# A change to a kernel

A Trainium2 kernel in raw Bass. Each change is traced through the code before it is run; then its result is given, and at the end why.

## The inputs

From the reference program:

~~~python
kernel_name = 'mk_seq_preln_d2_jaxref_r4_506c82'
~~~

The reference program's inputs, by name, type and shape:

~~~text
L0_attn_x: float32 [1, 4096, 256]
L0_attn_ln1_w: float32 [4, 256]
L0_attn_ln1_b: float32 [4, 256]
L0_attn_attn_w: float32 [4, 256, 768]
L0_attn_attn_b: float32 [4, 768]
L0_attn_aproj_w: float32 [4, 256, 256]
L0_attn_aproj_b: float32 [4, 256]
L0_attn_ln2_w: float32 [4, 256]
L0_attn_ln2_b: float32 [4, 256]
L0_attn_fc_w: float32 [4, 256, 1024]
L0_attn_fc_b: float32 [4, 1024]
L0_attn_mproj_w: float32 [4, 1024, 256]
L0_attn_mproj_b: float32 [4, 256]
L0_ffn_router_w: float32 [256, 8]
L0_ffn_router_b: float32 [8]
L0_ffn_expert_w: float32 [8, 256, 256]
L0_ffn_expert_b: float32 [8, 256]
L1_attn_u_w: float32 [512, 256]
L1_attn_u_b: float32 [512]
L1_attn_v_w: float32 [512, 256]
L1_attn_v_b: float32 [512]
L1_attn_o_w: float32 [256, 512]
L1_attn_o_b: float32 [256]
L1_attn_t_zero: float32 [8, 1]
L1_attn_t_pos: float32 [8, 511]
L1_ffn_Wr: float32 [256, 8]
L1_ffn_br: float32 [8]
L1_ffn_ln_g: float32 [256]
L1_ffn_ln_b: float32 [256]
L1_ffn_W1: float32 [8, 256, 1024]
L1_ffn_b1: float32 [8, 1024]
L1_ffn_W2: float32 [8, 1024, 256]
L1_ffn_b2: float32 [8, 256]
~~~

## The kernel

This version passes the check below. Parts that the changes do not touch are left out, as marked.

~~~python
from contextlib import ExitStack
import concourse.bass as bass
from concourse import mybir
F32 = mybir.dt.float32
ALU = mybir.AluOpType
ACT = mybir.ActivationFunctionType
AX_X = mybir.AxisListType.X
P = 128
S = 4096
E = 256
EH = E // P
L = 4
H = 16
HD = E // H
QW = 3 * HD
CT = 4
CW = CT * P
NC = S // CW
NT = S // P
NG = L * NC
F = 4 * E
FC = F // P
NX = 8
D1 = 512
MC = D1 // P
XW = 2 * EH * F
# ... lines 27 to 32 stand in the diff
TURN = 0.15915494309189535
ROUND = 12582912.0
TWO_PI = 6.2831845
def shape_constants():
    import numpy as np
    h = np.arange(H)
    base = np.zeros((H, H))
    for k in range(H // 2 + 1):
        g = np.sqrt(1 / H) if k in (0, H // 2) else np.sqrt(2 / H)
        base[:, k] = g * np.cos(2 * np.pi * h * k / H)
        if 0 < k < H // 2:
            base[:, H // 2 + k] = g * np.sin(2 * np.pi * h * k / H)
    one = np.float32
    k = np.fft.fftfreq(H).astype(one)[[*range(H // 2 + 1), *range(1, H // 2)]]
    ks = np.fft.fftfreq(S).astype(one)[:, None, None]
    km = np.sqrt(ks ** 2 + k[None, :, None] ** 2 + k[None, None, :] ** 2 + one(1e-10))
    filt = np.cos(np.arctan(np.log(km + one(1e-10)).astype(np.float64))).reshape(S, E)
    lam = np.arange(S, dtype=one) / one(S)
    t = np.arange(S, dtype=one) * one(0.1)
# ... lines 52 to 54 left out
    return {
        "c_heads": np.kron(base, base).astype(one),
        "c_filter": np.ascontiguousarray(scale.reshape(P, EH, S)).astype(one),
        "c_low": np.triu(np.ones((P, P)), 1).astype(one),
        "c_slot": np.arange(SLOTS).astype(one),
        "c_token": np.arange(S).reshape(NC, P, CT).transpose(1, 0, 2).reshape(P, NT).astype(one),
        "c_fill": np.tile(np.array([0] * (2 * E + 1) + [S] + [0] * (PAY - 2 * E - 2)), (P, 1)).astype(one),
# ... lines 62 to 64 left out
def attention(nc, d, x, ident, bank, order, filled):
    with ExitStack() as ctx:
        def sb(name, *shape):
            return ctx.enter_context(nc.sbuf_tensor(name, [P, *shape], F32))
        filt = sb("filt", 2, EH, CW)
# ... lines 70 to 73 left out
        mp_w = sb("mp_w", FC, E)
# ... lines 75 to 77 left out
        fc_b = sb("fc_b", FC)
# ... lines 79 to 81 left out
        xt1 = sb("xt1", EH, CW)
        xt2 = sb("xt2", EH, CW)
# ... lines 84 to 86 left out
        whole = sb("whole", 2, 2, H, QW)
# ... lines 88 to 92 left out
        ham_t = sb("ham_t", EH, CW)
        coef = sb("coef", EH, CW)
        hid = sb("hid", FC, CW)
# ... lines 96 to 105 left out
        names = """x_in0 x_rest ident_in heads_in ap_in filt_in0 filt_in1 at_w_in ln1_in at_s_in fc_w_in mp_w_in mp_s_in
            before_in back_pe back_act t1_pe t1_act qkv_pe qkv_act added biased pool_step prep cosd
            ham_step ham_done third_step third_done turn_step whole_done tp_pe tp_act r_pe filt_dve g_pe res1 var1 rs1_pool ln1_done var2 rs2_pool
            ln2_done t2_pe t2_act fc_pe gelu mm_pe res2 pb_done mb_done eps held_pool held_sp zeroed""".split()
        s = {n: ctx.enter_context(nc.semaphore(n)) for n in names}
# ... lines 111 to 137 left out
        block = ctx.enter_context(nc.Block())
        @block.sync
        def _(sp):
            def by_channel(to, name, l, done):
                sp.dma_start(to, d[name][l].rearrange("(k p) -> p k", p=P),
                             allow_slow_non_contiguous=True).then_inc(s[done], 16)
            def matrix(to, name, l, done):
                sp.dma_start(to, d[name][l].rearrange("(k p) n -> p k n", p=P)).then_inc(s[done], 16)
# ... lines 146 to 165 left out
            def load_before(g, parity, start):
# ... lines 167 to 170 left out
                first = qkv[0:1, 0, 1:HW1, :] if start else qkv[P - 1:P, CT * (1 - parity) + CT - 1, 1:HW1, :]
                sp.dma_start(dif[0:1, 0, 0, :, :], first).then_inc(s["before_in"], 16)
            def load_filter(g, c, parity):
                hold(sp, s["filt_dve"], g - 1)
                sp.dma_start(filt[:, parity, :, :], d["c_filter"][:, :, bass.ds(CW * c, CW)]).then_inc(s[f"filt_in{parity}"], 16)
# ... lines 176 to 178 left out
            def layer(l, last):
                for c in range(NC):
                    if c == 3 and not (isinstance(l, int) and l == 0):
                        hold(sp, s["fc_pe"], FC * NC * l)
                        hold(sp, s["gelu"], FC * NC * l)
# ... lines 184 to 194 left out
            for l in range(L):
                sp.dma_start(hid[:, 2 * l:2 * l + 2, 0:E],
# ... lines 197 to 207 left out
        def _(pe):
            def turn(rows_of, done):
                for e in range(EH):
                    for t in range(CT):
                        mm = pe.transpose(bank[e][:, t * P:(t + 1) * P], rows_of[:, t, e * P:(e + 1) * P], ident[:, :])
                mm.then_inc(s[done], 1)
            def compose_back():
                pe.wait_ge(s["heads_in"], 16)
                pe.wait_ge(s["ap_in"], 16 * L)
                for l in range(L):
                    for e in range(EH):
                        for k in range(EH):
                            mm = pe.matmul(bank[2 + l][:, e * E:(e + 1) * E], heads[:, k, e * P:(e + 1) * P],
                                           hid[:, 2 * l + k, 0:E], start=(k == 0), stop=(k == EH - 1))
                mm.then_inc(s["back_pe"], 1)
            def step(n, parity):
# ... lines 224 to 227 left out
                if on(n):
# ... lines 229 to 231 left out
                    for t in range(CT):
                        for j in range(2):
                            if t:
                                after(pe, s["qkv_act"], 8 * n + (2 * t + j - 1))
                            for k in range(EH):
                                mm = pe.matmul(bank[6 + j][:, 0:W2], xt1[:, k, t * P:(t + 1) * P],
                                               at_w[:, k, W2 * j:W2 * j + W2], start=(k == 0), stop=(k == EH - 1))
                            mm.then_inc(s["qkv_pe"], 1)
# ... lines 240 to 243 left out
                if on(n - 2):
# ... lines 245 to 249 left out
                    for e in range(EH):
                        for k in range(EH):
                            mm = pe.matmul(bank[6 + e][:, :], heads[:, k, e * P:(e + 1) * P], ham_t[:, k, :],
                                           start=(k == 0), stop=(k == EH - 1))
                    mm.then_inc(s["r_pe"], 1)
                if on(n - 3):
# ... lines 256 to 258 left out
                    for f in range(FC):
                        if f > 1:
                            after(pe, s["gelu"], FC * (n - 3) + (f - 1))
                        for k in range(EH):
                            mm = pe.matmul(bank[2 + f % 2][:, :], fc_w[:, k, f * P:(f + 1) * P], xt2[:, k, :],
                                           start=(k == 0), stop=(k == EH - 1))
                        mm.then_inc(s["fc_pe"], 1)
# ... lines 266 to 274 left out
                if on(n - 3):
                    after(pe, s["gelu"], FC * (n - 2))
                if on(n - 2):
                    after(pe, s["filt_dve"], n - 1)
                    for b in range(2):
                        for t in range(2):
                            at = (2 * b + t) * P
                            for k in range(EH):
                                mm = pe.matmul(bank[2 + b][:, t * E:(t + 1) * E], coef[:, k, at:at + P],
                                               back_w[:, bass.ds((n - 2) // NC, 1), k, :].rearrange("p l e -> p (l e)"),
                                               start=(k == 0), stop=(k == EH - 1))
                    mm.then_inc(s["g_pe"], 1)
                if on(n - 3):
                    after(pe, s["mp_w_in"], 16 * ((n - 3) // NC + 1))
                    after(pe, s["res2"], n - 3)
                    for b in range(2):
                        for t in range(2):
                            at = (2 * b + t) * P
                            for f in range(FC):
                                mm = pe.matmul(bank[4 + b][:, t * E:(t + 1) * E], hid[:, f, at:at + P],
                                               mp_w[:, f, :], start=(f == 0), stop=(f == FC - 1))
                        mm.then_inc(s["mm_pe"], 1)
# ... lines 297 to 299 left out
        def _(act):
            def turned(ln, to, done):
                for e in range(EH):
                    ins = nc.scalar.activation(to[:, e, :], bank[e][:, :], ACT.Identity,
                                               bias=ln[:, 1, e:e + 1], scale=ln[:, 0, e:e + 1])
                ins.then_inc(s[done], 1)
            def whole_turns(g, b, parity):
                i = 2 * g + b
                a = CT * parity + 2 * b
                to = turns1[:, :, :, :] if b else cosv[:, 0, :, :, :]
# ... lines 310 to 315 left out
                nc.scalar.activation(to, qkv[:, a:a + 2, 1:HW1, :], ACT.Identity, scale=TURN,
                                     bias=quarter[:, 0:1]).then_inc(k, 1)
                act.wait_ge(k, 2 * i + 1)
                nc.scalar.activation(whole[:, b, :, :, :], to, ACT.Identity,
                                     bias=up_to_whole[:, 0:1]).then_inc(k, 1)
                act.wait_ge(k, 2 * i + 2)
                nc.scalar.activation(whole[:, b, :, :, :], whole[:, b, :, :, :], ACT.Identity,
# ... lines 323 to 327 left out
            def step(n, parity):
                if on(n - 2):
                    after(act, s["tp_pe"], n - 1)
                    for e in range(EH):
                        ins = nc.scalar.activation(ham_t[:, e, :], bank[e][:, :], ACT.Copy)
                    ins.then_inc(s["tp_act"], 1)
                if on(n):
                    after(act, s["ham_done"], 2 * (n - 1))
                    for t in range(CT):
                        for j in range(2):
                            after(act, s["qkv_pe"], 8 * n + (2 * t + j + 1))
                            to = qkv[:, CT * parity + t, 1 + 8 * j:9 + 8 * j, :]
                            nc.scalar.activation(to.rearrange("p h w -> p (h w)"), bank[6 + j][:, 0:W2],
                                                 ACT.Copy).then_inc(s["qkv_act"], 1)
# ... lines 342 to 351 left out
                if on(n - 3):
                    for f in range(FC):
                        after(act, s["fc_pe"], FC * (n - 3) + (f + 1))
                        if f == 0:
                            after(act, s["mm_pe"], 2 * (n - 3))
                        nc.scalar.activation(hid[:, f, :], bank[2 + f % 2][:, :], ACT.Gelu,
# ... lines 358 to 366 left out
                if isinstance(n, int) and n == 1:
                    act.wait_ge(s["back_pe"], 1)
                    for l in range(L):
                        ins = nc.scalar.activation(back_w[:, l, :, :].rearrange("p k n -> p (k n)"),
                                                   bank[2 + l][:, :], ACT.Copy)
# ... lines 372 to 375 left out
        def _(pool):
            def minus(o, a, b):
                return nc.gpsimd.tensor_tensor(o, a, b, ALU.subtract)
# ... lines 379 to 382 left out
            def prep(i, b, parity):
# ... lines 384 to 393 left out
                minus(cosv[:, b, :, :, :], turns, whole[:, b, :, :, :]).then_inc(s["prep"], 1)
            def third_part(g, b, parity):
                i = 2 * g + b
                B, C = quaternions(b, parity)[1:]
                to, other = third[:, b, :, :, :], term[:, :, :, :]
# ... lines 399 to 403 left out
                nc.gpsimd.tensor_tensor(to, B[0], C[3], ALU.mult).then_inc(k, 1)
                for j, (p, q, f) in enumerate(((B[2], C[1], ALU.add), (B[3], C[0], ALU.subtract), (None, None, ALU.add))):
                    hold(pool, k, 5 * i + (2 * j + 1))
                    ins = nc.gpsimd.tensor_tensor(to, to, other, f)
# ... lines 408 to 419 left out
            def step(n, parity):
# ... lines 421 to 434 left out
                if on(n):
                    hold(pool, s["at_s_in"], 32 * (n // NC + 1))
                    for t in range(CT):
# ... lines 438 to 440 left out
                        plus(rows_of, rows_of, at_b[:, :]).then_inc(s["added"], 1)
                        hold(pool, s["added"], CT * n + (t + 1))
# ... lines 443 to 460 left out
            for to, v in ((half, -0.5), (quarter, 0.25), (up_to_whole, ROUND), (down_again, -ROUND)):
                nc.gpsimd.memset(to[:, :], v).then_inc(s["zeroed"], 1)
# ... lines 463 to 465 left out
        def _(dve):
# ... lines 467 to 476 left out
            def norm(g, to, mv, rs, done=None):
                for t in range(CT):
                    ins = nc.vector.tensor_scalar(to(t), tile(g, t), mv[:, t, 0:1], rs[:, t:t + 1],
                                                  ALU.subtract, ALU.mult)
# ... lines 481 to 488 left out
            def hamilton(g, b, parity):
# ... lines 490 to 493 left out
                to = ham[:, 2 * b:2 * b + 2, :].rearrange("p t (h d) -> p t h d", h=H)
                t0 = hb[0][:, :, :, :]
                u, v, z, acc, w = [hb[j][:, :, :, :] for j in range(1, 6)]
                mul, add, sub = ALU.mult, ALU.add, ALU.subtract
# ... lines 498 to 517 left out
                op(to, A[0], acc, mul)
# ... lines 519 to 528 left out
                op(to, to, acc, sub, 19)
                op(v, v, u, add, 20)
                op(to, to, z, sub, 22)
                op(v, A[2], v, mul, 23)
                dve.wait_ge(s["ham_step"], base + 26)
                nc.vector.tensor_tensor(to, to, v, sub).then_inc(s["ham_done"], 1)
# ... lines 535 to 557 left out
                        ins = nc.vector.tensor_tensor(
                            coef[:, e, :], bank[6 + e][:, :],
                            filt[:, parity, e, :], ALU.mult)
                    ins.then_inc(s["filt_dve"], 1)
                if on(n + 1):
                    after(dve, s["rs1_pool"], 2 * (n + 2) if first_norm else n + 2 + NC)
                    after(dve, s["t1_pe"], n + 1)
                    after(dve, s["t2_pe"], n - 2)
                    norm(n + 1, lambda t: xn[:, t, :], mv1, rs1, "ln1_done")
                if on(n - 1):
                    hamilton(n - 1, 1, 1 - parity)
                if on(n - 2):
                    after(dve, s["pb_done"], n - 1)
                    after(dve, s["g_pe"], n - 1)
                    add_banks(n - 2, 2, "res1", lambda b: None)
                    stats(n - 2, mv2, "var2")
            steps(dve, step)
def tail(nc, d, out, x, ident, bank, order, filled):
# ... lines 576 to 588 stand in the diff
        w1 = arena[:, 0:NX * XW].rearrange("p (x w) -> p x w", x=NX)[:, :, 0:EH * F].rearrange("p x (k f) -> p x k f", k=EH)
        w2 = arena[:, 0:NX * XW].rearrange("p (x w) -> p x w", x=NX)[:, :, EH * F:].rearrange("p x (f n) -> p x f n", f=FC)
        eb = sb("eb", CT, E)
        ub = sb("ub", MC)
        vb = sb("vb", MC)
        tz = sb("tz", MC)
        ob = sb("ob", E)
        rw = sb("rw", 2, EH, NX)
        rb = sb("rb", 2, NX)
# ... lines 598 to 606 stand in the diff
        ve = sb("ve2", NT)
        sc = [sb(f"sc{i}", NT) for i in range(5)]
        half = sb("half2", 3, NT)
        lg = sb("lg", NT, NX)
        ex = sb("ex", NT, NX)
        pick = sb("pick", NT, NX)
        mg = sb("mg", NT, NX)
        mx = sb("mx", NT)
        gate = sb("gate", NT)
        low = sb("low", P)
        ones = sb("ones", P)
        count = sb("count", NX)
        tiles = sb("tiles", NX)
        ends = [sb("ends0", NX), sb("ends1", NX)]
        owner = sb("owner", SLOTS)
        slot_no = sb("slot_no", SLOTS)
        token = sb("token", NT)
        dest = sb("dest", NT)
        dest_i = ctx.enter_context(nc.sbuf_tensor("dest_i", [P, NT], I32))
# ... lines 626 to 632 stand in the diff
            xs_pe xs_act hr_pe hr_dve ht_pe ht_act y_pe y_dve out0 out1 held3""".split()
        s = {n: ctx.enter_context(nc.semaphore("f_" + n)) for n in names}
# ... lines 635 to 641 stand in the diff
        xn_t = hid[:, 4, 0:EH * P].rearrange("p (k n) -> p k n", k=EH)
        y_b = hid[:, 5, 0:E]
        ge = hid[:, 6, 0:SLOTS * NX].rearrange("p (n x) -> p n x", x=NX)
        b2 = rt[:, :, :, :].rearrange("p a k n -> p (a k n)").rearrange("p (x e) -> p x e", x=NX)
        in_n = [rows[:, 0, b, :] for b in range(2)]
        in_r = [rows[:, b, 2:4, :].rearrange("p t e -> p (t e)")[:, 0:PAY - E] for b in range(2)]
        res = [rows[:, 1, b, :] for b in range(2)]
        tok = [toki[:, b:b + 1] for b in range(2)]
        xc = x[:, :, :].rearrange("p (c t) e -> p c t e", t=CT)
        def after(eng, what, value):
            if not isinstance(value, int) or value > 0:
                eng.wait_ge(what, value)
        def slots(eng, step):
            for n in range(-1, 4):
                step(n, n % 2, n // 2)
            with eng.Fori(2, SLOTS // 2 - 1) as pair:
                for b in range(2):
                    step(2 * pair + b, b, pair)
            for n in range(SLOTS - 2, SLOTS + 1):
                step(n, n % 2, n // 2)
        block = ctx.enter_context(nc.Block())
        def load(eng, e, done):
            eng.dma_start(w1[:, e, :, :], d["L1_ffn_W1"][e].rearrange("(k p) f -> p k f", p=P)).then_inc(s[done], 16)
            eng.dma_start(w2[:, e, :, :], d["L1_ffn_W2"][e].rearrange("(k p) f -> p k f", p=P)).then_inc(s[done], 16)
        @block.sync
        def _(sp):
            for c in range(NC):
                sp.dma_start(x0[:, c], x_in[:, c]).then_inc(s[f"x0_in{c}"], 16)
            for i, (w, b) in enumerate((("L0_ffn_router_w", "L0_ffn_router_b"), ("L1_ffn_Wr", "L1_ffn_br"))):
                sp.dma_start(rw[:, i, :, :], d[w].rearrange("(k p) n -> p k n", p=P)).then_inc(s["rw_in"], 16)
# ... lines 672 to 682 stand in the diff
            heads = d["L1_attn_t_zero"].rearrange("(m h) o -> h (m o)", h=2)
            for h in range(2):
                sp.dma_start(tz[64 * h:64 * h + 64, :], heads[h].partition_broadcast(64), allow_slow_non_contiguous=True).then_inc(s["at_in"], 16)
            sp.dma_start(ob[:, :], d["L1_attn_o_b"].partition_broadcast(P)).then_inc(s["at_in"], 16)
            for i, name in enumerate(("L1_ffn_ln_g", "L1_ffn_ln_b")):
                sp.dma_start(lng[:, i, :], d[name].rearrange("(k p) -> p k", p=P), allow_slow_non_contiguous=True).then_inc(s["e2_in"], 16)
            sp.dma_start(b1[:, :, :], d["L1_ffn_b1"].rearrange("x (f p) -> p x f", p=P), allow_slow_non_contiguous=True).then_inc(s["e2_in"], 16)
            sp.dma_start(low[:, :], d["c_low"]).then_inc(s["const_in"], 16)
            sp.dma_start(slot_no[:, :], d["c_slot"].partition_broadcast(P)).then_inc(s["const_in"], 16)
            sp.dma_start(token[:, :], d["c_token"]).then_inc(s["const_in"], 16)
            sp.wait_ge(s["ex_pe"], NT)
            for e in range(NX // 2):
                if e == 2:
                    sp.wait_ge(s["o_pe"], NC)
                    sp.wait_ge(s["logits"], 2 * NC)
                load(sp, e, "w_in")
                sp.wait_ge(s["w_in"], 32 * (e + 1))
            sp.dma_start(b2, d["L1_ffn_b2"].rearrange("x e -> (x e)").partition_broadcast(P)).then_inc(s["b2_in"], 16)
            def fetch(n, b, first):
                if not first:
# ... lines 703 to 705 left out
                if not first:
                    sp.wait_ge(s["y_dve"], n - 1)
                    sp.sem_inc(s["held3"], 1)
                sp.dma_start(in_r[b], order[bass.ds(P * n, P), E:PAY]).then_inc(s[f"r_in{b}"], 16)
# ... lines 710 to 716 left out
        def _(pe):
            def turn(kind, c, of):
                pe.wait_ge(s["rows_" + kind], c + 1)
                before = {"a": [("a", c)], "b": [("a", NC), ("b", c), ("c", c - 3)],
                          "c": [("b", min(c + 4, NC)), ("c", c)]}[kind]
                for other, count in before:
                    after(pe, s["evac_" + other], count)
                for e in range(EH):
                    for t in range(CT):
                        mm = pe.transpose(bank[e][:, t * P:(t + 1) * P], of(t)[:, e * P:(e + 1) * P], ident[:, :])
                mm.then_inc(s["turned_" + kind], 1)
            def route(i, c, of):
                pe.wait_ge(s["evac_" + "ac"[i]], c + 1)
                for t in range(CT):
                    for k in range(EH):
                        mm = pe.matmul(bank[2 if i == 0 else 5][:, NX * (CT * c + t):NX * (CT * c + t + 1)],
                                       of[:, k, t * P:(t + 1) * P], rw[:, i, k, :], start=(k == 0), stop=(k == EH - 1))
                mm.then_inc(s["logits"], 1)
            def biases():
                pe.wait_ge(s["picked"], 1)
                for c in range(NC):
                    mm = pe.transpose(bank[c // 4][0:NX * CT, P * (c % 4):P * (c % 4 + 1)],
                                      mg[:, CT * c:CT * c + CT, :].rearrange("p t x -> p (t x)"), ident[:, :])
                mm.then_inc(s["mgt_pe"], 1)
                pe.wait_ge(s["mgt_act"], 1)
                for c in range(NC):
                    if c > 2:
                        pe.wait_ge(s["bias_dve"], c - 2)
                    for t in range(CT):
                        mm = pe.matmul(bank[2 + 2 * (c % 3) + t // 2][:, (t % 2) * E:(t % 2 + 1) * E],
                                       mgt[0:NX * CT, P * c:P * c + P], eb[0:NX * CT, t, :], start=True, stop=True)
                    mm.then_inc(s["bias_pe"], 1)
            pe.wait_ge(s["rw_in"], 16 * 5)
# ... lines 750 to 771 stand in the diff
                if c:
                    pe.wait_ge(s["o_dve"], c)
                for t in range(CT):
                    for m in range(MC):
                        mm = pe.matmul(bank[6 + t // 2][:, (t % 2) * E:(t % 2 + 1) * E], su[:, m, t * P:(t + 1) * P],
                                       ow[:, m, :], start=(m == 0), stop=(m == MC - 1))
                mm.then_inc(s["o_pe"], 1)
            def route_c(c):
                turn("c", c, lambda t: pay[:, CT * c + t, 0:E])
                route(1, c, rt_c)
            for c in range(NC):
# ... lines 783 to 798 stand in the diff
            route_c(NC - 3)
            project(NC - 1)
            route_c(NC - 2)
            route_c(NC - 1)
            pe.wait_ge(s["picked"], 2)
            pe.wait_ge(s["const_in"], 48)
            pe.wait_ge(s["u_act"], 8 * NC)
            pe.wait_ge(s["o_dve"], NC)
            picked = pick[:, :, :].rearrange("p t x -> p (t x)")
            pe.matmul(bank[4][:, 0:NT * NX], low[:, :], picked, start=True, stop=True)
            pe.matmul(bank[3][:, 0:NT * NX], ones[:, :], picked, start=True, stop=True).then_inc(s["ranks_pe"], 1)
            def expert(n):
                return pe.value_load(owner_i[0:1, bass.ds(n, 1)], min_val=0, max_val=NX - 1)
            def step(n, b, pair):
                up = not isinstance(n, int) or 0 <= n < SLOTS
                down = not isinstance(n, int) or n > 0
                if up:
                    e = expert(n)
                if down:
                    e_down = expert(n - 1)
                if up:
# ... lines 820 to 822 left out
                    for q in range(2):
                        for k in range(EH):
                            mm = pe.matmul(bank[1 + q][:, :], xn_t[:, k, :],
                                           w1[:, bass.ds(e, 1), k, 512 * q:512 * q + 512].rearrange("p x f -> p (x f)"),
                                           start=(k == 0), stop=(k == EH - 1))
                    mm.then_inc(s["hr_pe"], 1)
                if not isinstance(n, int) or n + 1 < SLOTS:
                    after(pe, s[f"n_in{1 - b}"], 16 * (pair + (b + 1)))
                    after(pe, s["xs_act"], n + 1)
                    for k in range(EH):
                        mm = pe.transpose(bank[0][:, k * P:(k + 1) * P], in_n[1 - b][:, k * P:(k + 1) * P], ident[:, :])
                    mm.then_inc(s["xs_pe"], 1)
                if down:
                    after(pe, s["ht_act"], n)
                    after(pe, s["y_dve"], n - 1)
                    for f in range(FC):
                        mm = pe.matmul(bank[5][:, 0:E], h_t[:, f, :], w2[:, bass.ds(e_down, 1), f, :].rearrange("p x n -> p (x n)"),
                                       start=(f == 0), stop=(f == FC - 1))
                    mm.then_inc(s["y_pe"], 1)
                if up:
                    after(pe, s["hr_dve"], n + 1)
                    after(pe, s["ht_act"], n)
                    for f in range(FC):
                        mm = pe.transpose(bank[3 + f // 4][:, (f % 4) * P:(f % 4 + 1) * P], h_rows[:, f * P:(f + 1) * P], ident[:, :])
                    mm.then_inc(s["ht_pe"], 1)
            pe.wait_ge(s["owners"], 1)
# ... lines 849 to 880 stand in the diff
                    act.wait_ge(s["u_pe"], 8 * c + q + 1)
                    to, b = ((su, ub), (sv, vb))[q % 2]
                    nc.scalar.activation(to[:, q // 2, :], bank[2 + (8 * c + q) % 3][:, :], ACT.Silu,
                                         bias=b[:, q // 2:q // 2 + 1]).then_inc(s["u_act"], 1)
                if c > 2:
                    evac_c(c - 3)
            for c in range(NC - 3, NC):
                evac_c(c)
            act.wait_ge(s["e2_in"], 48)
            softmax(1)
            def step(n, b, pair):
                if not isinstance(n, int) or n + 1 < SLOTS:
                    after(act, s["xs_pe"], n + 2)
                    after(act, s["hr_pe"], n + 1)
                    for k in range(EH):
                        ins = nc.scalar.activation(xn_t[:, k, :], bank[0][:, k * P:(k + 1) * P], ACT.Identity,
                                                   bias=lng[:, 1, k:k + 1], scale=lng[:, 0, k:k + 1])
                    ins.then_inc(s["xs_act"], 1)
                if not isinstance(n, int) or 0 <= n < SLOTS:
# ... lines 900 to 902 left out
                    for f in range(FC):
# ... lines 904 to 910 left out
        def _(pool):
# ... lines 912 to 923 left out
            for i, v in enumerate((-0.5, 0.5, -1.0)):
# ... lines 925 to 927 left out
            def add_in(c):
                pool.wait_ge(s[f"x0_in{c}"], 16)
                nc.gpsimd.tensor_tensor(xc[:, c], xc[:, c], x0[:, c], ALU.add).then_inc(s["added"], 1)
            def small(kind, c):
                now = slice(CT * c, CT * c + CT)
# ... lines 933 to 935 left out
                pool.wait_ge(s["moments_" + kind], c + 1)
                plus(v, var, EPS)
                if kind == "a":
                    last = nc.gpsimd.tensor_tensor(rstd, v, half[:, 0, now], ALU.pow)
                elif kind == "b":
# ... lines 941 to 946 left out
                    plus(a, rstd, 1.0)
                    times(b, rstd, mean)
                    last = nc.gpsimd.tensor_scalar(b, b, -1.0, 1.0, ALU.mult, ALU.mult)
                else:
                    power(rstd, v, half[:, 0, now])
                    times(v, rstd, rstd)
                    times(v, v, var)
                    plus(v, v, EPS)
                    power(t, v, half[:, 0, now])
                    times(t, t, rstd)
                    last = nc.gpsimd.tensor_tensor(ir, v, half[:, 1, now], ALU.pow)
                last.then_inc(s["small_" + kind], 1)
            def add_ob(c):
                pool.wait_ge(s["ahead"], c + 1)
                nc.gpsimd.tensor_tensor(xc[:, c], xc[:, c], ob[:, :].unsqueeze(1).broadcast_to([P, CT, E]),
                                        ALU.add).then_inc(s["ob_done"], 1)
            add_in(0)
            for c in range(NC):
# ... lines 965 to 970 stand in the diff
            add_ob(0)
            for c in range(NC):
                if c + 1 < NC:
                    add_ob(c + 1)
                small("c", c)
            pool.wait_ge(filled, 16 * SLOTS)
            pool.wait_ge(s["dest_done"], 1)
            for i in range(NT):
                nc.gpsimd.indirect_dma_start(order, bass.IndirectOffsetOnAxis(dest_i[:, i:i + 1], 0), pay[:, i, :], None,
                                             bounds_check=SLOTS * P - 1, oob_is_err=False).then_inc(s["sent"], 16)
            pool.wait_ge(s["sent"], 16 * NT)
            pool.wait_ge(s["w_in"], 32 * (NX // 2))
            for e in range(NX // 2, NX):
                load(pool, e, "w_late")
                pool.wait_ge(s["w_late"], 32 * (e - NX // 2 + 1))
                pool.sem_inc(s["w_in"], 32)
            def step(n, b, pair):
                if isinstance(n, int) and not 0 < n <= SLOTS:
# ... lines 989 to 992 left out
                nc.gpsimd.indirect_dma_start(out_rows, bass.IndirectOffsetOnAxis(tok[1 - b], 0), res[1 - b], None,
                                             bounds_check=S - 1, oob_is_err=False).then_inc(s[f"out{1 - b}"], 16)
# ... lines 995 to 998 left out
        def _(dve):
# ... lines 1000 to 1008 left out
            def norm(kind, c, scale):
                dve.wait_ge(s["small_" + kind], c + 1)
                if kind == "a":
                    after(dve, s["turned_a"], c - 1)
                else:
                    dve.wait_ge(s["turned_a"], NC)
                    after(dve, s["turned_b"], c - 1)
                for t in range(CT):
                    i = CT * c + t
                    ins = V.tensor_scalar(rows[:, c % 2, t, :], x[:, i, :], mv[:, i, 0:1], scale[:, i:i + 1],
                                          ALU.subtract, ALU.mult)
                ins.then_inc(s["rows_" + kind], 1)
            def choose(i):
# ... lines 1022 to 1033 left out
                V.tensor_tensor(lg[:, :, :], lg[:, :, :], mx[:, :].unsqueeze(2).broadcast_to([P, NT, NX]), ALU.subtract).then_inc(s["expd"], 1)
# ... lines 1035 to 1041 left out
                V.tensor_tensor(pick[:, :, :], pick[:, :, :], mx[:, :].unsqueeze(2).broadcast_to([P, NT, NX]), ALU.is_equal)
                dve.wait_ge(s["expd"], 2 * i + 2)
                V.tensor_reduce(gate[:, :], ex[:, :, :], AX_X, ALU.add)
                dve.drain()
                V.reciprocal(gate[:, :], gate[:, :])
                dve.drain()
                V.tensor_tensor(mg[:, :, :], pick[:, :, :], gate[:, :].unsqueeze(2).broadcast_to([P, NT, NX]), ALU.mult).then_inc(s["picked"], 1)
            def add(c, b0, wait=None):
                for b in range(2):
                    part = xc[:, c, 2 * b:2 * b + 2, :].rearrange("p t e -> p (t e)")
                    ins = V.tensor_tensor(part, part, bank[b0 + b][:, :], ALU.add)
                return ins
            def moments(c):
                dve.wait_ge(s["added"], c + 1)
                stats(c).then_inc(s["moments_a"], 1)
            moments(0)
            for c in range(NC):
                if c + 1 < NC:
                    moments(c + 1)
# ... lines 1061 to 1066 stand in the diff
            def norm_b(c):
                norm("b", c, sc[1])
                for t in range(CT):
                    i = CT * c + t
                    ins = V.tensor_scalar(x[:, i, :], x[:, i, :], sc[2][:, i:i + 1], sc[3][:, i:i + 1], ALU.mult, ALU.add)
                ins.then_inc(s["ahead"], 1)
            def gated(c):
                dve.wait_ge(s["u_act"], 8 * (c + 1))
                for m in range(MC):
                    ins = V.scalar_tensor_tensor(out=su[:, m, :], in0=sv[:, m, :], scalar=tz[:, m:m + 1], in1=su[:, m, :],
                                                 op0=ALU.mult, op1=ALU.mult)
                ins.then_inc(s["prod"], 1)
            def result(c):
                dve.wait_ge(s["ob_done"], c + 1)
                dve.wait_ge(s["o_pe"], c + 1)
                for b in range(2):
                    a = CT * c + 2 * b
                    ins = V.tensor_tensor(pay[:, a:a + 2, E:2 * E], x[:, a:a + 2, :],
                                          bank[6 + b][:, :].rearrange("p (t e) -> p t e", t=2), ALU.add)
                ins.then_inc(s["o_dve"], 1)
                stats(c, lambda i: pay[:, i, E:2 * E]).then_inc(s["moments_c"], 1)
            def norm_c(c):
                dve.wait_ge(s["small_c"], c + 1)
                for t in range(CT):
                    i = CT * c + t
                    ins = V.tensor_scalar(pay[:, i, 0:E], pay[:, i, E:2 * E], mv[:, i, 0:1], sc[1][:, i:i + 1],
# ... lines 1093 to 1098 stand in the diff
                    ins = V.scalar_tensor_tensor(out=x[:, i, :], in0=bank[4 * (i % 2) + e // 2][:, (e % 2) * E:(e % 2 + 1) * E],
                                                 scalar=mg[:, i, e:e + 1], in1=x[:, i, :], op0=ALU.mult, op1=ALU.add)
                ins.then_inc(s["ex_dve"], 1)
                if i % CT == CT - 1:
                    stats(i // CT).then_inc(s["moments_b"], 1)
                if i == 2 * CT - 1:
# ... lines 1105 to 1110 stand in the diff
                    result(c - 1)
                if c > 1:
                    norm_c(c - 2)
                gated(c)
            result(NC - 1)
            norm_c(NC - 2)
            norm_c(NC - 1)
            choose(1)
            dve.wait_ge(s["const_in"], 48)
            V.tensor_copy(pay[:, :, 2 * E:2 * E + 1], gate[:, :].unsqueeze(2))
            V.tensor_copy(pay[:, :, 2 * E + 1:2 * E + 2], token[:, :].unsqueeze(2))
            V.memset(pay[:, :, 2 * E + 2:PAY], 0.0)
            dve.wait_ge(s["ranks_pe"], 1)
            per_tile = bank[3][:, 0:NT * NX].rearrange("p (t x) -> p t x", x=NX)
            V.memset(lg[:, 0:1, :], 0.0)
            V.tensor_copy(lg[:, 1:NT, :], per_tile[:, 0:NT - 1, :])
            dve.drain()
            a, b = lg, ex
# ... lines 1129 to 1138 left out
            V.tensor_scalar(tiles[:, :], tiles[:, :], ROUND, ROUND, ALU.add, ALU.subtract)
# ... lines 1140 to 1147 left out
            V.tensor_tensor(v[:, :], end[:, :], tiles[:, :], ALU.subtract)
# ... lines 1149 to 1184 left out
def program(nc, d, out):
    with ExitStack() as ctx:
        x = ctx.enter_context(nc.sbuf_tensor("x", [P, NT, E], F32))
        ident = ctx.enter_context(nc.sbuf_tensor("ident", [P, P], F32))
        bank = [ctx.enter_context(nc.psum_tensor(f"bank{i}", [P, 512], F32)) for i in range(8)]
        order = nc.dram_tensor("order", [SLOTS * P, PAY], F32).ap()
        filled = ctx.enter_context(nc.semaphore("filled"))
        attention(nc, d, x, ident, bank, order, filled)
        tail(nc, d, out, x, ident, bank, order, filled)
_INS = ["L0_attn_x", "L0_attn_ln1_w", "L0_attn_ln1_b", "L0_attn_attn_w", "L0_attn_attn_b", "L0_attn_aproj_w",
        "L0_attn_aproj_b", "L0_attn_ln2_w", "L0_attn_ln2_b", "L0_attn_fc_w", "L0_attn_fc_b", "L0_attn_mproj_w",
        "L0_attn_mproj_b", "L0_ffn_router_w", "L0_ffn_router_b", "L0_ffn_expert_w", "L0_ffn_expert_b",
        "L1_attn_u_w", "L1_attn_u_b", "L1_attn_v_w", "L1_attn_v_b", "L1_attn_o_w", "L1_attn_o_b",
        "L1_attn_t_zero", "L1_ffn_Wr", "L1_ffn_br", "L1_ffn_ln_g", "L1_ffn_ln_b", "L1_ffn_W1", "L1_ffn_b1",
        "L1_ffn_W2", "L1_ffn_b2"]
_TURNED = ["L1_attn_u_w", "L1_attn_v_w", "L1_attn_o_w"]
_SHAPE = (1, S, E)
def kernel(**inputs):
# ... lines 1203 to 1211 left out
    for name, a in arrays.items():
        aps[name] = nc.dram_tensor(name, a.shape, mybir.dt.from_np(a.dtype), kind="ExternalInput").ap()
    out = nc.dram_tensor("out", _SHAPE, F32, kind="ExternalOutput").ap()
# ... lines 1215 to 1217 left out
~~~

## The check

Each version is built for the chip and then run in the instruction-level simulator with its race detector on. The run must end, and the outputs must be finite and agree with the reference within bounds. A version can fail by a data race, a semaphore race, a deadlock, NaN or inf, wrong values, a read of memory that it has not written, or a refusal by the build. The simulator fills memory that was never written with NaN and refuses most reads of bytes that still belong to an earlier tile.

## Change 1, to the kernel above

~~~diff
--- before.py
+++ after.py
@@ -27,6 +27,7 @@
 PAY = 2 * E + 4
 SLOTS = NT + NX
 I32 = mybir.dt.int32
+F32R = mybir.dt.float32r
 HW1 = H + 1
 W2 = 3 * E // 2
 EPS = 1e-5
@@ -576,13 +577,29 @@
     with ExitStack() as ctx:
         def sb(name, *shape):
             return ctx.enter_context(nc.sbuf_tensor(name, [P, *shape], F32))
-        arena = sb("arena", NX // 2 * XW + NT * PAY)
-        xt = arena[:, 0:EH * S].rearrange("p (k s) -> p k s", k=EH)
+        def shared(name, *shape):
+            with nc.sbuf_tensor(name, [P, *shape], F32) as t:
+                return t
+        def sbr(name, *shape):
+            return ctx.enter_context(nc.sbuf_tensor(name, [P, *shape], F32R))
+        arena = shared("arena", NX // 2 * XW + NT * PAY)
+        xt_hi = sbr("xt_hi_parts", NC, EH, CW)
+        ew_lo = sbr("ew_lo_parts", EH, NX * E)
+        uv_lo = sbr("uv_lo_parts", 2, EH, D1)
+        sb("arena_gap0", NX // 2 * XW - NC * EH * CW - EH * NX * E - 2 * EH * D1)
+        xt_lo = sbr("xt_lo_parts", NC, EH, CW)
+        sb("arena_gap1", (NT - CT) * PAY - NC * EH * CW)
+        uv_hi = sbr("uv_hi_parts", 2, EH, D1)
+        sb("arena_gap2", CT * PAY - 2 * EH * D1)
+        def whole(at, n, pattern, **sizes):
+            return arena[:, at:at + n].rearrange(pattern, **sizes)
+        xt_whole = whole(NX // 2 * XW, NC * EH * CW, "p (c k s) -> p c k s", c=NC, k=EH)
+        xt = (xt_hi, xt_lo)
         a0 = EH * S
-        ew = arena[:, a0:a0 + EH * NX * E].rearrange("p (k x n) -> p k x n", k=EH, x=NX)
+        ew_whole = whole(a0, EH * NX * E, "p (k x n) -> p k (x n)", k=EH, x=NX)
         a0 += EH * NX * E
-        uw, vw = (arena[:, a0 + i * EH * D1:a0 + (i + 1) * EH * D1].rearrange("p (k n) -> p k n", k=EH)
-                  for i in range(2))
+        uv_whole = whole(a0, 2 * EH * D1, "p (w k n) -> p w k n", w=2, k=EH)
+        uv = (uv_hi, uv_lo)
         ow = arena[:, a0 + 2 * EH * D1:a0 + 2 * EH * D1 + MC * E].rearrange("p (k n) -> p k n", k=MC)
         x0 = arena[:, NX // 2 * XW:NX // 2 * XW + NT * E].rearrange("p (c t e) -> p c t e", c=NC, t=CT)
         pay = arena[:, NX // 2 * XW:].rearrange("p (i w) -> p i w", w=PAY)
@@ -598,9 +615,11 @@
         prio = sb("prio", NX)
         lng = sb("lng", 2, EH)
         b1 = sb("b1", NX, FC)
-        rt = sb("rt", 2, EH, CW)
+        rt = shared("rt", 2, EH, CW)
+        rt_hi = sbr("rt_hi_parts", 2, EH, CW)
         rows = sb("rows", 2, CT, E)
-        hid = sb("hid2", FC, CW)
+        hid = shared("hid2", FC, CW)
+        ew_hi = sbr("ew_hi_parts", EH, NX * E)
         su, sv = hid[:, 0:MC, :], hid[:, MC:2 * MC, :]
         stat = sb("stat2", CT, 6)
         mv = sb("mv", NT, 2)
@@ -626,7 +645,7 @@
         toki = ctx.enter_context(nc.sbuf_tensor("toki", [P, 2], I32))
         owner_i = ctx.enter_context(nc.sbuf_tensor("owner_i", [1, SLOTS], I32))
         names = """x0_in0 x0_in1 x0_in2 x0_in3 x0_in4 x0_in5 x0_in6 x0_in7 added ew_in rw_in at_in e2_in moments_a moments_b moments_c small_a small_b small_c rows_a rows_b rows_c
-            turned_a turned_b turned_c evac_a evac_b evac_c
+            ew_hi ew_lo xt_lo uv_hi uv_lo rt_lo turned_a turned_b turned_c evac_a evac_b evac_c
             logits eb_in zero picked expd mgt_pe mgt_act bias_pe bias_dve ex_pe ex_dve held2
             pool2 u_pe u_act prod o_pe o_dve ahead ob_done
             w_late w_in b2_in const_in ranks_pe dest_done owners sent n_in0 n_in1 r_in0 r_in1
@@ -635,7 +654,10 @@
         by_row = "b (c p t) e -> p (b c) t e"
         x_in = d["L0_attn_x"].rearrange(by_row, p=P, t=CT)
         out_rows = out.rearrange("b s e -> (b s) e")
-        mgt = hid[:, 0:2, :].rearrange("p f n -> p (f n)")
+        ew = (ew_hi, ew_lo)
+        rt_whole = whole(EH * S + EH * CW, 2 * EH * CW, "p (b k n) -> p b k n", b=2, k=EH)
+        rt_lo = ew_lo[:, :, :].rearrange("p k n -> p (k n)")[:, EH * CW:3 * EH * CW].rearrange("p (b k n) -> p b k n", b=2, k=EH)
+        mgt = rt[:, 0, :, :].rearrange("p k n -> p (k n)")
         rt_c = arena[:, EH * S:EH * S + EH * CW].rearrange("p (k n) -> p k n", k=EH)
         h_rows = hid[:, 0:2, :].rearrange("p f n -> p (f n)")
         h_t = hid[:, 2:4, :].rearrange("p f n -> p (f n)").rearrange("p (f n) -> p f n", f=FC)
@@ -672,11 +694,12 @@
                 sp.dma_start(rb[:, i, :], d[b].partition_broadcast(P)).then_inc(s["rw_in"], 16)
             sp.dma_start(prio[:, :], d["c_prio"].partition_broadcast(P)).then_inc(s["rw_in"], 16)
             for k in range(EH):
-                sp.dma_start(ew[:, k, :, :], d["L0_ffn_expert_w"][:, k * P:(k + 1) * P, :].rearrange("x p n -> p x n")).then_inc(s["ew_in"], 16)
+                sp.dma_start(ew_whole[:, k, :].rearrange("p (x n) -> p x n", x=NX),
+                             d["L0_ffn_expert_w"][:, k * P:(k + 1) * P, :].rearrange("x p n -> p x n")).then_inc(s["ew_in"], 16)
             sp.wait_ge(s["zero"], 1)
             for t in range(CT):
                 sp.dma_start(eb[NX * t:NX * t + NX, t, :], d["L0_ffn_expert_b"]).then_inc(s["eb_in"], 16)
-            for to, name in ((uw, "L1_attn_u_w"), (vw, "L1_attn_v_w"), (ow, "L1_attn_o_w")):
+            for to, name in ((uv_whole[:, 0], "L1_attn_u_w"), (uv_whole[:, 1], "L1_attn_v_w"), (ow, "L1_attn_o_w")):
                 sp.dma_start(to[:, :, :], d[name].rearrange("(k p) n -> p k n", p=P)).then_inc(s["at_in"], 16)
             for to, name in ((ub, "L1_attn_u_b"), (vb, "L1_attn_v_b")):
                 sp.dma_start(to[:, :], d[name].rearrange("(k p) -> p k", p=P), allow_slow_non_contiguous=True).then_inc(s["at_in"], 16)
@@ -750,22 +773,28 @@
             for c in range(NC):
                 turn("a", c, lambda t: rows[:, c % 2, t, :])
                 if c:
-                    route(0, c - 1, xt[:, :, CW * (c - 1):CW * c])
-            route(0, NC - 1, xt[:, :, CW * (NC - 1):CW * NC])
+                    route(0, c - 1, xt_whole[:, c - 1])
+            route(0, NC - 1, xt_whole[:, NC - 1])
             pe.wait_ge(s["eb_in"], 16 * CT)
             biases()
-            pe.wait_ge(s["ew_in"], 32)
+            pe.wait_ge(s["ew_lo"], 1)
             pe.wait_ge(s["bias_dve"], NC)
             for i in range(NT):
+                if i % CT == 0:
+                    pe.wait_ge(s["xt_lo"], i // CT + 1)
                 if i > 1:
                     pe.wait_ge(s["ex_dve"], i - 1)
                 for q in range(4):
+                    to, cols = bank[4 * (i % 2) + q][:, :], slice(512 * q, 512 * q + 512)
                     for k in range(EH):
-                        mm = pe.matmul(bank[4 * (i % 2) + q][:, :], xt[:, k, P * i:P * i + P],
-                                       ew[:, k, 2 * q:2 * q + 2, :].rearrange("p x n -> p (x n)"),
-                                       start=(k == 0), stop=(k == EH - 1))
+                        a = [part[:, i // CT, k, P * (i % CT):P * (i % CT + 1)] for part in xt]
+                        w = [part[:, k, cols] for part in ew]
+                        pe.matmul(to, a[0], w[0], start=(k == 0), stop=False)
+                        pe.matmul(to, a[0], w[1], start=False, stop=False)
+                        mm = pe.matmul(to, a[1], w[0], start=False, stop=(k == EH - 1))
                 mm.then_inc(s["ex_pe"], 1)
             pe.wait_ge(s["at_in"], 16 * 8)
+            pe.wait_ge(s["uv_lo"], 1)
             pe.wait_ge(s["ex_dve"], NT)
             def project(c):
                 pe.wait_ge(s["prod"], c + 1)
@@ -783,16 +812,20 @@
                 turn("b", c, lambda t: rows[:, c % 2, t, :])
                 if c:
                     project(c - 1)
-                pe.wait_ge(s["evac_b"], c + 1)
+                pe.wait_ge(s["rt_lo"], c + 1)
                 for m in range(MC):
-                    for j, w in enumerate((uw, vw)):
+                    for j in range(2):
                         q = 2 * m + j
                         n = 8 * c + q
                         if n >= 3:
                             pe.wait_ge(s["u_act"], n - 2)
+                        to = bank[2 + n % 3][:, :]
                         for k in range(EH):
-                            mm = pe.matmul(bank[2 + n % 3][:, :], w[:, k, m * P:(m + 1) * P],
-                                           rt[:, c % 2, k, :], start=(k == 0), stop=(k == EH - 1))
+                            w = [part[:, j, k, m * P:(m + 1) * P] for part in uv]
+                            a = [part[:, c % 2, k, :] for part in (rt_hi, rt_lo)]
+                            pe.matmul(to, w[0], a[0], start=(k == 0), stop=False)
+                            pe.matmul(to, w[0], a[1], start=False, stop=False)
+                            mm = pe.matmul(to, w[1], a[0], start=False, stop=(k == EH - 1))
                         mm.then_inc(s["u_pe"], 1)
                 if c > 2:
                     route_c(c - 3)
@@ -849,32 +882,40 @@
             slots(pe, step)
         @block.scalar
         def _(act):
-            def evac(kind, c, to):
+            def evac(kind, c, *to):
                 act.wait_ge(s["turned_" + kind], c + 1)
                 for e in range(EH):
-                    ins = nc.scalar.activation(to(e), bank[e][:, :], ACT.Copy)
+                    for place in to:
+                        ins = nc.scalar.activation(place[:, e, :], bank[e][:, :], ACT.Copy)
                 ins.then_inc(s["evac_" + kind], 1)
             def softmax(i):
                 act.wait_ge(s["expd"], 2 * i + 1)
                 nc.scalar.activation(ex[:, :, :], lg[:, :, :], ACT.Exp).then_inc(s["expd"], 1)
             for c in range(NC):
-                evac("a", c, lambda e: xt[:, e, CW * c:CW * c + CW])
+                act.wait_ge(s["added"], c + 1)
+                evac("a", c, xt_hi[:, c], xt_whole[:, c])
+                if c == 3:
+                    act.wait_ge(s["ew_in"], 32)
+                    nc.scalar.activation(ew_hi[:, :, :], ew_whole, ACT.Copy).then_inc(s["ew_hi"], 1)
             softmax(0)
             act.wait_ge(s["mgt_pe"], 1)
             for b in range(2):
                 ins = nc.scalar.activation(mgt[0:NX * CT, 512 * b:512 * b + 512], bank[b][0:NX * CT, :], ACT.Copy)
             ins.then_inc(s["mgt_act"], 1)
             act.wait_ge(s["at_in"], 16 * 8)
+            act.wait_ge(s["added"], NC)
+            nc.scalar.activation(uv_hi[:, :, :, :], uv_whole, ACT.Copy).then_inc(s["uv_hi"], 1)
+            act.wait_ge(s["at_in"], 16 * 8)
             act.wait_ge(s["ex_pe"], NT)
             act.wait_ge(s["bias_pe"], NC)
             def evac_c(c):
                 if c:
                     act.wait_ge(s["logits"], NC + c)
-                evac("c", c, lambda e: rt_c[:, e, :])
+                evac("c", c, rt_c)
             for c in range(NC):
                 if c > 1:
                     act.wait_ge(s["u_pe"], 8 * (c - 1))
-                evac("b", c, lambda e: rt[:, c % 2, e, :])
+                evac("b", c, rt_hi[:, c % 2], rt_whole[:, c % 2])
                 for q in range(8):
                     if q == 0 and c:
                         act.wait_ge(s["o_pe"], c)
@@ -965,6 +1006,12 @@
                 if c + 1 < NC:
                     add_in(c + 1)
                 small("a", c)
+            def rest(to, whole, first):
+                return nc.gpsimd.tensor_tensor(to, whole, first, ALU.subtract)
+            pool.wait_ge(s["ew_hi"], 1)
+            rest(ew_lo[:, :, :], ew_whole, ew_hi[:, :, :].bitcast(F32)).then_inc(s["ew_lo"], 1)
+            pool.wait_ge(s["uv_hi"], 1)
+            rest(uv_lo[:, :, :, :], uv_whole, uv_hi[:, :, :, :].bitcast(F32)).then_inc(s["uv_lo"], 1)
             for c in range(NC):
                 small("b", c)
             pool.wait_ge(s["at_in"], 16 * 8)
@@ -1061,6 +1108,10 @@
                 norm("a", c, sc[0])
             dve.wait_ge(s["rw_in"], 80)
             choose(0)
+            def split_rows(c):
+                V.tensor_tensor(xt_lo[:, c], xt_whole[:, c], xt_hi[:, c].bitcast(F32), ALU.subtract).then_inc(s["xt_lo"], 1)
+            split_rows(0)
+            split_rows(1)
             for c in range(NC):
                 dve.wait_ge(s["bias_pe"], c + 1)
                 add(c, 2 + 2 * (c % 3)).then_inc(s["bias_dve"], 1)
@@ -1093,6 +1144,8 @@
                                           ALU.subtract, ALU.mult)
                 ins.then_inc(s["rows_c"], 1)
             for i in range(NT):
+                if i % CT == 0 and i // CT + 2 < NC:
+                    split_rows(i // CT + 2)
                 dve.wait_ge(s["ex_pe"], i + 1)
                 for e in range(NX):
                     dve.drain()
@@ -1105,6 +1158,8 @@
                     norm_b(0)
             dve.wait_ge(s["at_in"], 16 * 8)
             for c in range(NC):
+                dve.wait_ge(s["evac_b"], c + 1)
+                V.tensor_tensor(rt_lo[:, c % 2], rt_whole[:, c % 2], rt_hi[:, c % 2].bitcast(F32), ALU.subtract).then_inc(s["rt_lo"], 1)
                 if c + 1 < NC:
                     norm_b(c + 1)
                 if c:
~~~

### Trace

1. The diff in order.
   - `F32R` is added.
   - `arena`, `rt` and `hid2` become `shared` tensors: allocated, released, then overlaid by float32r tensors and gaps.
   - Views `xt_whole`, `ew_whole`, `uv_whole`, `rt_whole` and `rt_lo` appear, and `mgt` moves from `hid` to `rt`.
   - Semaphores `ew_hi ew_lo xt_lo uv_hi uv_lo rt_lo` are added.
   - SP loads weights through the whole views.
   - PE: the expert and u/v matmuls become three float32r products each, with new waits.
   - ACT: `evac` writes several places, and makes `ew_hi` and `uv_hi`.
   - Pool makes `ew_lo` and `uv_lo`. DVE makes `xt_lo` and `rt_lo`.

2. Layout of the arena, in floats. `XW` = 2·2·1024 = 4096, so NX/2·XW = 16384; PAY = 516, NT·PAY = 16512; total 32896.
   - `xt_hi` 0–8192, `ew_lo` 8192–12288, `uv_lo` 12288–14336, gap0 of 2048 to 16384.
   - `xt_lo` 16384–24576, gap1 of 28·516−8192 = 6256 to 30832.
   - `uv_hi` 30832–32880, gap2 of 16 to 32896.

   The total matches the old arena exactly. `rt_hi` takes 2048 floats over `rt`, and `ew_hi` 4096 over `hid` (8·512). Each overlay ends where its shared tensor ended, so the following tensors keep their places and space does not grow. All gaps are multiples of 64 bytes.

3. Aliases that follow. `ew_whole` (8192) lies on `ew_lo`; `uv_whole` (12288) on `uv_lo`; `xt_whole` (16384) on both `x0` and `xt_lo`. `rt_whole` at 8192+1024 = 9216 lies on `rt_lo`, which is `ew_lo[1024:3072]`. `rt_c` is 8192–9216, clear of `rt_lo`. `ow` is 14336–15360, inside gap0. Every low part is therefore computed in place, elementwise, same order and size.

4. Does `evac("a", ...)` overwrite `x0` before Pool reads it? `x0[:, c]` and `xt_whole[:, c]` are the same 1024 floats. Pool's `add_in(c)` increments `added` on completion, and ACT has `act.wait_ge(s["added"], c + 1)` just before. For c = 0 it waits for 1, for c = 7 for 8. The new wait closes this, and the DMA write precedes Pool's read through `x0_in{c}`.

5. Is `xt_whole` replaced by `xt_lo` before the router reads it? `route(0, c, xt_whole[:, c])` is counted by `logits`; `split_rows` comes after `choose(0)`. The head of `choose` is left out, but it fills `lg` for all 32 tiles, from logits including the last `route(0, NC - 1)`, and `picked` follows. DVE therefore has PE's last read of `xt_whole`, and behind it ACT's writes of both parts, in its past. The exact wait line is unseen.

6. `xt_lo` counting: two splits precede the bias loop, giving 2. DVE at i = 0 adds the third, at i = 4 the fourth, at i = 20 the eighth (20//4+2 = 7). PE at i = 0 needs 1, at i = 8 needs 3, at i = 28 needs 8. DVE makes the third before waiting for `ex_pe` 1, so PE at 8 is never behind a split that waits for it.

7. `ew_hi` and `ew_lo`. ACT at c == 3 waits `ew_in` 32, both loads, and copies into the `hid` bytes. Did anything still use `hid`? `mgt` was the early user and now sits in `rt`; `su`/`sv` are written only after ACT's `ex_pe` NT wait. Pool waits `ew_hi`, subtracts in place, increments `ew_lo`; PE waits `ew_lo` 1. No SP wait precedes the `ew_in` DMAs, so ACT is not held by `zero`.

8. `mgt` in `rt[:, 0]`: 1024 columns, the size it had. ACT writes it, PE reads it in `biases`, and `rt_hi[:, 0]` overwrites it only after `act.wait_ge(s["bias_pe"], NC)`. Closed.

9. `uv_hi`. ACT waits `at_in` 128. The increments are three weights, two biases, two `tz` halves and one `ob`: 8·16 = 128, so the load is complete. Bytes 30832 up are tile 28 of `pay`, chunk 7 (28·516 = 14448). `result(7)` writes there after `o_pe` 8; PE's `project(7)` follows all u/v matmuls, so the reads of `uv_hi` are finished. `result(6)` ends at 30832. Pool's `uv_lo` is in place after `uv_hi`, and PE waits `uv_lo`.

10. Can Pool's wait for `uv_hi` hang? ACT reaches it after `expd` 1, `mgt_pe` and `added` 8. Those need DVE's `choose(0)` and PE's `biases`, which need Pool only for `small("a")` and earlier setup, already issued. `small("b")` comes later and is first needed by `norm_b(0)` at i = 7. PE's early expert tiles need `ew_lo`, which is ahead of the `uv_hi` wait on Pool. No cycle.

11. `rt` rotation. ACT for c = 0 writes `rt_whole[:, 0]` over `ew_lo`; `ex_pe` NT is met first. DVE waits `evac_b` c+1, subtracts, increments `rt_lo`; PE waits `rt_lo` c+1. For c = 2 ACT waits `u_pe` 8: all readers of slot 0 from chunk 0 are done, and they followed DVE's `rt_lo` 1. For c = 7 it waits 48, which covers chunk 5.

12. Does DVE's early wait on `evac_b` c+1 deadlock? Take c = 4. `evac_b` 5 needs ACT through iteration 3, with its silus and `evac_c(0)`, and PE's `turn("b", 4)`. `rows_b` 5 came from `norm_b(4)` in DVE iteration 3. PE iteration 3 needs `project(2)` (`gated(2)`, DVE iteration 2), `rt_lo` 4 (start of DVE iteration 3) and `route_c(0)` (`norm_c(0)`, iteration 2). Nothing lies at or after DVE's own wait. At c = 0 `norm_b(0)` was done earlier, and at c = 7 the same offsets hold.

13. The doubled `evac`: only the last activation increments. ScalarE is strict FIFO, per the Trainium skill's tensor engine page, and the previous code also used one increment for two activations. With e = 1, the last write is the whole view, after both high parts.

14. Accumulation: per bank, the first product of k = 0 has `start`, the third of k = 1 has `stop`; six matmuls run in order and no other group opens in the bank. The PSUM page's rule of `first_mm` on the first matmul only is met. Widths are 512 fp32, one bank. Both operands of each product are float32r, and each is written through a float32r view by ACT, Pool or DVE, never by DMA.

15. Values: high·high + high·low + low·high leaves out only low·low, far below the retained terms. Routing in layer 0 still uses full fp32 `xt_whole` and `rw`. Layer 1 routing could move only on a near tie.

16. Later reuse: weight load e = 0, 1 covers 0–8192 (`xt_hi`) after `ex_pe` NT; e = 2, 3 (8192–16384) wait for `o_pe` NC and `logits` 2·NC, past all `rt_lo`, `rt_c`, `uv_lo` and `ow` reads. `b2` over `rt` follows these. Each overlay is written under its own handle before being read.

17. What is left is the builder's treatment of a handle used after release, and float32r outputs from Pool; the Trainium skill does not say anything against either. The riskiest new access is `xt_whole` over `x0`, closed by `act.wait_ge(s["added"], c + 1)`. The waits form a complete chain, so a pass is expected.

Verdict before the run: it passes the check (chance of passing: 77 in 100).

### Result

The version passed the check.

## Why change 1 passed

A near version read memory that it had not written, or went out of bounds:

~~~text
RuntimeError: Attempt to read data for sbuf tensor hid2 (id: 72) accessed memory that's potentially conflicting with
  - ew_hi_parts (line 584, 
~~~

From that version to this one:

~~~diff
--- before.py
+++ after.py
@@ -595,5 +595,4 @@
             return arena[:, at:at + n].rearrange(pattern, **sizes)
         xt_whole = whole(NX // 2 * XW, NC * EH * CW, "p (c k s) -> p c k s", c=NC, k=EH)
-        xt_hi_whole = whole(0, NC * EH * CW, "p (c k s) -> p c k s", c=NC, k=EH)
         xt = (xt_hi, xt_lo)
         a0 = EH * S
@@ -601,5 +600,4 @@
         a0 += EH * NX * E
         uv_whole = whole(a0, 2 * EH * D1, "p (w k n) -> p w k n", w=2, k=EH)
-        uv_hi_whole = whole(NX // 2 * XW + (NT - CT) * PAY, 2 * EH * D1, "p (w k n) -> p w k n", w=2, k=EH)
         uv = (uv_hi, uv_lo)
         ow = arena[:, a0 + 2 * EH * D1:a0 + 2 * EH * D1 + MC * E].rearrange("p (k n) -> p k n", k=MC)
@@ -657,7 +655,5 @@
         x_in = d["L0_attn_x"].rearrange(by_row, p=P, t=CT)
         out_rows = out.rearrange("b s e -> (b s) e")
-        ew_hi_whole = hid[:, :, :].rearrange("p f n -> p (f n)").rearrange("p (k n) -> p k n", k=EH)
         ew = (ew_hi, ew_lo)
-        rt_hi_whole = rt[:, :, :, :]
         rt_whole = whole(EH * S + EH * CW, 2 * EH * CW, "p (b k n) -> p b k n", b=2, k=EH)
         rt_lo = ew_lo[:, :, :].rearrange("p k n -> p (k n)")[:, EH * CW:3 * EH * CW].rearrange("p (b k n) -> p b k n", b=2, k=EH)
@@ -1014,7 +1010,7 @@
                 return nc.gpsimd.tensor_tensor(to, whole, first, ALU.subtract)
             pool.wait_ge(s["ew_hi"], 1)
-            rest(ew_lo[:, :, :], ew_whole, ew_hi_whole).then_inc(s["ew_lo"], 1)
+            rest(ew_lo[:, :, :], ew_whole, ew_hi[:, :, :].bitcast(F32)).then_inc(s["ew_lo"], 1)
             pool.wait_ge(s["uv_hi"], 1)
-            rest(uv_lo[:, :, :, :], uv_whole, uv_hi_whole).then_inc(s["uv_lo"], 1)
+            rest(uv_lo[:, :, :, :], uv_whole, uv_hi[:, :, :, :].bitcast(F32)).then_inc(s["uv_lo"], 1)
             for c in range(NC):
                 small("b", c)
@@ -1114,5 +1110,5 @@
             choose(0)
             def split_rows(c):
-                V.tensor_tensor(xt_lo[:, c], xt_whole[:, c], xt_hi_whole[:, c], ALU.subtract).then_inc(s["xt_lo"], 1)
+                V.tensor_tensor(xt_lo[:, c], xt_whole[:, c], xt_hi[:, c].bitcast(F32), ALU.subtract).then_inc(s["xt_lo"], 1)
             split_rows(0)
             split_rows(1)
@@ -1164,5 +1160,5 @@
             for c in range(NC):
                 dve.wait_ge(s["evac_b"], c + 1)
-                V.tensor_tensor(rt_lo[:, c % 2], rt_whole[:, c % 2], rt_hi_whole[:, c % 2], ALU.subtract).then_inc(s["rt_lo"], 1)
+                V.tensor_tensor(rt_lo[:, c % 2], rt_whole[:, c % 2], rt_hi[:, c % 2].bitcast(F32), ALU.subtract).then_inc(s["rt_lo"], 1)
                 if c + 1 < NC:
                     norm_b(c + 1)
~~~

The easiest place to break is a read of overlaid bytes through the wrong tensor. `hid` (`hid2`) comes from `shared`, whose bytes `ew_hi_parts` then takes. ACT writes them under the second name: `nc.scalar.activation(ew_hi[:, :, :], ew_whole, ACT.Copy)`.

The near version's Pool subtraction read them back through `ew_hi_whole`, a view of `hid`. The message refuses a read of `hid2` because `ew_hi_parts` conflicts. It does not print the instruction, but the diff gives it: `rest(ew_lo[:, :, :], ew_whole, ew_hi_whole)` is the only read through `hid` that the repair changes, and the repaired version passes.

In both versions `pool.wait_ge(s["ew_hi"], 1)` stands before the read, so order was not at fault. The passing line reads `ew_hi[:, :, :].bitcast(F32)`: the same bytes as fp32, under the tensor that wrote them. The subtraction for `uv_lo` changes in the same way.

The in-place operands keep the rule too. `ew_whole` is written by DMA and read under `arena`; `ew_lo` is then written and read under its own name.

The deciding rule comes from the message and the check's text: the simulator refuses most reads through a tensor of bytes that another tensor wrote last. The near version on a chip: not run.

The trace in hindsight. One detail of step 9 is off, without effect: its positions are floats, not bytes, and `result(6)` writes columns `E:2 * E`, so it ends at 30828; tile 27 itself ends at 30832, still clear of `uv_hi`. The sentence that decided it is in step 16: "Each overlay is written under its own handle before being read." It is right but was not shown line by line; the `.bitcast(F32)` reads were never quoted, and step 14 covers only the matmul operands.

Recounted: the arena parts sum to 32896, `at_in` reaches 8·16 = 128, `xt_lo` reaches 8, and `u_pe` 48 covers chunk 5.

Step 5 rested on the left-out head of `choose`. The run settles step 17's doubts for the build and simulator: tensors used after `shared` returns, and float32r outputs from Pool, are accepted.

To carry over. Where a change overlays a second tensor on a released one, check for each read that the bytes were last written under the same tensor; for another dtype, bitcast the writer's tensor instead of taking a view of the old one.
